# A change to a kernel

A Trainium2 kernel in raw Bass. Each change is traced through the code before it is run; then its result is given, and at the end why.

## The inputs

From the reference program:

~~~python
kernel_name = 'mk_lm_tower_d1_tok_ids1024_r4_e086c0'
~~~

The reference program's inputs, by name, type and shape:

~~~text
x: int32 [4, 2048]
L0_tok_emb_0: float32 [5000, 256]
L0_tok_proj_0: float32 [256, 256]
L0_tok_emb_1: float32 [5000, 64]
L0_tok_proj_1: float32 [256, 64]
L0_tok_emb_2: float32 [15000, 16]
L0_tok_proj_2: float32 [256, 16]
L0_tok_emb_3: float32 [7000, 4]
L0_tok_proj_3: float32 [256, 4]
L0_attn_Wq: float32 [256, 256]
L0_attn_Wk: float32 [256, 256]
L0_attn_Wv: float32 [256, 256]
L0_attn_Wo: float32 [256, 256]
L0_attn_fmq_w: float32 [32, 32]
L0_attn_fmq_b: float32 [32]
L0_attn_fmk_w: float32 [32, 32]
L0_attn_fmk_b: float32 [32]
L0_attn_rms_w: float32 [32]
L0_ffn_router_prob: float32 [4, 512, 4]
L0_ffn_norm_w: float32 [256]
L0_ffn_norm_b: float32 [256]
L0_ffn_q_w: float32 [256, 256]
L0_ffn_q_b: float32 [256]
L0_ffn_k_w: float32 [256, 256]
L0_ffn_k_b: float32 [256]
L0_ffn_v_w: float32 [256, 256]
L0_ffn_v_b: float32 [256]
L0_ffn_o_w: float32 [256, 256]
L0_ffn_o_b: float32 [256]
~~~

## The kernel

This version passes the check below. Parts that the changes do not touch are left out, as marked.

~~~python
import concourse.bass as bass
from concourse import mybir
from contextlib import ExitStack
import numpy as np
F32 = mybir.dt.float32
F32R = mybir.dt.float32r
I32 = mybir.dt.int32
ALU = mybir.AluOpType
ACT = mybir.ActivationFunctionType
AX = mybir.AxisListType
P = 128
B, T, D, H, E = 4, 2048, 256, 8, 4
DH = D // H
KD = D // P
NB = T // E
TB = NB // P
CUT = [0, 5000, 10000, 25000, 32000]
DE = [256, 64, 16, 4]
ECOL = [0, 256, 320, 336, 340]
TAIL = ECOL[4] - 256
EPS = 1e-5
QSCALE = float(2 * DH) ** -0.5
PAIRS = H // 2
NK = [2, 1, 1, 1]
MK = [[128, 128], [128], [64], [32]]
NKSUM = [0, 2, 3, 4, 5]
class Chain:
    def __init__(self, eng, sem, base=0):
        self.eng, self.sem, self.base, self.k = eng, sem, base, 0
    def link(self, ins):
        self.k += 1
        ins.then_inc(self.sem, 1)
        self.eng.wait_ge(self.sem, self.base + self.k)
def token_stage(nc, a, scr):
    ctx = ExitStack()
    with ctx:
        def sb(name, shape, dt=F32):
            return ctx.enter_context(nc.sbuf_tensor(name, shape, dt))
        sems = {}
        def sem(name):
            if name not in sems:
                sems[name] = ctx.enter_context(nc.semaphore("s1_" + name))
            return sems[name]
        bank = [ctx.enter_context(nc.psum_tensor(f"tb{i}", [P, 512], F32)) for i in range(8)]
# ... lines 45 to 69 left out
        index = sb("index", [P, 4, B * T // P], I32)
# ... lines 71 to 103 left out
        with nc.Block() as block:
            @block.sync
            def _(sp):
                def load(dst, src):
                    sp.dma_start(dst, src).then_inc(sem("loaded"), 16)
                n = 0
                rows = lambda w: w.rearrange("(k p) n -> p k n", p=P)
                sp.wait_ge(sem("zeroed"), 3)
                for dst, src in [(tokens[:, :], a["tokens"]),
                                 (proj_t[:, 0:2, :], rows(a["proj_0_t"])),
                                 (proj_t[0:64, 2, :], a["proj_1_t"]),
                                 (proj_t[64:80, 2, :], a["proj_2_t"]),
                                 (proj_t[80:84, 2, :], a["proj_3_t"]),
                                 (wq_rows[:, :, :], rows(a["Wq"])), (wk_rows[:, :, :], rows(a["Wk"])),
                                 (wv_t[:, :, :], rows(a["Wv_t"])), (wo_t[:, :, :], rows(a["Wo_t"])),
                                 (fq_t[:, :, :], rows(a["q_w_t"])), (fk_t[:, :, :], rows(a["k_w_t"])),
                                 (fv_t[:, :, :], rows(a["v_w_t"])),
                                 (fv_b[:, :], a["v_b"].rearrange("(a n) -> a n", a=1).broadcast_to([P, D]))]:
                    load(dst, src)
                    n += 1
                for dst, src in [(fq_b, "q_b"), (fk_b, "k_b"), (nw, "norm_w"), (nb, "norm_b")]:
                    for k in range(KD):
                        load(dst[:, k:k + 1], a[src][k * P:(k + 1) * P].rearrange("(p a) -> p a", a=1))
                        n += 1
                for j in range(4):
                    rows32 = slice(DH * j, DH * j + DH)
                    load(rms_col[rows32, :], a["rms_w"].rearrange("(p a) -> p a", a=1))
                    load(bq_feat[rows32, :], a["fmq_b"].rearrange("(p a) -> p a", a=1))
                    load(bk_feat[rows32, :], a["fmk_b"].rearrange("(p a) -> p a", a=1))
                    n += 3
                assert n == 33
                for j in range(4):
                    rows32 = slice(DH * j, DH * j + DH)
                    sp.dma_start(fm_q[rows32, j, 0, :], a["fmq_w_t"]).then_inc(sem("fm_loaded"), 16)
                    sp.dma_start(fm_k[rows32, j, 0, :], a["fmk_w_t"]).then_inc(sem("fm_loaded"), 16)
            @block.gpsimd
            def _(pool):
                pool.memset(ident[:, :], 0.0).then_inc(sem("const"), 1)
                pool.memset(mask[:, :, :], 1.0).then_inc(sem("const"), 1)
                pool.memset(minus_half[:, :], -0.5)
                pool.wait_ge(sem("const"), 2)
                pool.affine_select(out=ident[:, :], in_=ident[:, :], compare_op=ALU.not_equal, fill=1.0,
                                   base=0, pattern=[[-1, P]], channel_multiplier=1).then_inc(sem("const"), 1)
                pool.affine_select(out=mask[:, :, :], in_=mask[:, :, :], compare_op=ALU.is_ge, fill=0.0,
                                   base=0, pattern=[[0, 4], [1, P]], channel_multiplier=-1)\
                    .then_inc(sem("const"), 1)
            @block.vector
            def _(dve):
                dve.memset(fm_q[:, :, :, :], 0.0).then_inc(sem("zeroed"), 1)
                dve.memset(fm_k[:, :, :, :], 0.0).then_inc(sem("zeroed"), 1)
                dve.memset(state[:, :, :], 0.0).then_inc(sem("zeroed"), 1)
                dve.wait_ge(sem("loaded"), 33 * 16)
                dve.wait_ge(sem("fm_loaded"), 8 * 16)
                c = Chain(dve, sem("setup_dve"))
                for fm in (fm_q, fm_k):
                    c.link(dve.tensor_scalar(fm[:, :, 1, :], fm[:, :, 0, :], -1.0, None, ALU.mult))
                for b in (bq_feat, bk_feat):
                    for r in (DH, 3 * DH):
                        c.link(dve.tensor_scalar(b[r:r + DH, :], b[r:r + DH, :], -1.0, None, ALU.mult))
                for k in range(KD):
                    c.link(dve.tensor_scalar(wo_s[:, k, :], wo_t[:, k, :], rms_col[:, 0:1], QSCALE,
                                             ALU.mult, ALU.mult))
                for i in range(4):
                    c.link(dve.tensor_scalar(lower[:, :], tokens[:, :], float(CUT[i]), 0.0,
                                             ALU.subtract, ALU.max))
                    c.link(dve.tensor_scalar(index[:, i, :], lower[:, :], float(CUT[i + 1] - CUT[i] - 1), None,
                                             ALU.min))
                    c.link(dve.tensor_scalar(lower[:, :], tokens[:, :], float(CUT[i]), None, ALU.is_ge))
                    c.link(dve.tensor_scalar(member[:, i, :], tokens[:, :], float(CUT[i + 1]), None, ALU.is_lt))
                    c.link(dve.tensor_tensor(member[:, i, :], member[:, i, :], lower[:, :], ALU.mult))
                for k in range(KD):
                    dve.wait_ge(sem("feat_w"), k + 1)
                    dve.tensor_copy(wq_feat[:, k, :], bank[2 * k][:, :])
                    dve.tensor_copy(wk_feat[:, k, :], bank[2 * k + 1][:, :])
            @block.tensor
            def _(pe):
                pe.wait_ge(sem("setup_dve"), 2)
                for k in range(KD):
                    for j in range(KD):
                        pe.matmul(bank[2 * k][:, j * 256:j * 256 + 256], wq_rows[:, j, k * P:k * P + P],
                                  fm_q[:, :, :, :].rearrange("p a b c -> p (a b c)"), start=True, stop=True)
                        last = pe.matmul(bank[2 * k + 1][:, j * 256:j * 256 + 256],
                                         wk_rows[:, j, k * P:k * P + P],
                                         fm_k[:, :, :, :].rearrange("p a b c -> p (a b c)"),
                                         start=True, stop=True)
                    last.then_inc(sem("feat_w"), 1)
        LINKS = 64
        with nc.Block() as block:
            @block.gpsimd
            def _(pool):
                tables = [a[f"emb_{i}"] for i in range(4)]
                def gather(f, par, tiles):
                    for tile in tiles:
                        for i in range(4):
                            pool.indirect_dma_start(
                                emb[:, par, tile, ECOL[i]:ECOL[i + 1]], None, tables[i],
                                bass.IndirectOffsetOnAxis(ap=idx_blk[:, par, i, tile:tile + 1], axis=0),
                            ).then_inc(sem(f"gathered{par}"), 16)
                def power(k, width, dst, count):
                    pool.wait_ge(sem("var_ready"), count)
                    pool.tensor_tensor(dst, k, minus_half[:, 0:width], ALU.pow).then_inc(sem("rstd_ready"), 1)
                pool.wait_ge(sem("indexed"), 2)
                gather(0, 0, range(TB))
                gather(1, 1, range(TB))
                power(veps[:, :], TB, rstd[:, :], 1)
                def body(t, last):
                    for e in range(E):
                        n = 4 * t + e
                        fwd = not (last and e == E - 1)
                        fwd2 = not (last and e >= E - 2)
                        if fwd:
                            power(veps[:, :], TB, rstd[:, :], 4 * n + 2)
                        if fwd2:
                            gather(n + 2, e % 2, (0, 1))
                        c = 1 if fwd else 0
                        power(ss[:, :], TB * H, rrms[:, :], 4 * n + 2 + c)
                        if fwd2:
                            gather(n + 2, e % 2, (2, 3))
                        power(veps[:, :], TB, rstd[:, :], 4 * n + 3 + c)
                        power(veps[:, :], TB, rstd[:, :], 4 * n + 4 + c)
                with pool.Fori(0, B - 1) as t:
                    body(t, False)
                body(B - 1, True)
            @block.sync
            def _(sp):
                def body(t):
                    for e in range(E):
                        n = 4 * t + e
                        sp.wait_ge(sem("resid_ready"), n + 1)
                        sp.dma_start(scr["resid"][bass.ds(n, 1)].rearrange("a p t d -> (a p) t d"),
                                     resid[:, :, :]).then_inc(sem("resid_stored"), 16)
                        for j in range(4):
                            sp.wait_ge(sem("hi_ready"), 4 * n + j + 1)
                            sp.dma_start(scr["hi"][bass.ds(4 * t + 2 * (j % 2) + j // 2, 1), :, e * NB:e * NB + NB]
                                         .rearrange("a p c -> (a p) c"), hi[:, j, :].bitcast(F32))\
                                .then_inc(sem("hi_stored"), 16)
                            sp.wait_ge(sem("lo_ready"), 4 * n + j + 1)
                            sp.dma_start(scr["lo"][bass.ds(4 * t + 2 * (j % 2) + j // 2, 1), :, e * NB:e * NB + NB]
                                         .rearrange("a p c -> (a p) c"), lo[:, j, :].bitcast(F32))\
                                .then_inc(sem("lo_stored"), 16)
                        sp.wait_ge(sem("v2_ready"), n + 1)
                        for k in range(KD):
                            sp.dma_start(scr["v"][bass.ds(8 * t + 4 * k + e, 1)].rearrange("a p t d -> (a p) t d"),
                                         v2[:, :, k * P:k * P + P]).then_inc(sem("v2_stored"), 16)
                with sp.Fori(0, B - 1) as t:
                    body(t)
                body(B - 1)
                sp.wait_ge(sem("resid_stored"), 16 * 4 * B)
                sp.wait_ge(sem("hi_stored"), 64 * 4 * B)
                sp.wait_ge(sem("lo_stored"), 64 * 4 * B)
                sp.wait_ge(sem("v2_stored"), 32 * 4 * B)
            @block.tensor
            def _(pe):
                def front_a(f, par, first):
                    pe.wait_ge(sem("masked"), f + 1)
                    if not first:
# ... lines 260 to 278 left out
                def front_c(f):
                    pe.wait_ge(sem("x1_ready"), f + 1)
                    for k in range(KD):
# ... lines 282 to 284 left out
                        mm.then_inc(sem("x1_t_done"), 1)
                def front_d(f, first):
                    pe.wait_ge(sem("x1_t_act"), f + 1)
                    pe.wait_ge(sem("x1_t_dve"), f + 1)
# ... lines 289 to 297 left out
                    for half in range(2):
# ... lines 299 to 304 left out
                        mm.then_inc(sem("v_done"), 1)
                def chunk_scores(n, e, c, first):
                    par = e % 2
                    if c == 0:
# ... lines 309 to 395 left out
                front_d(0, True)
                def body(t, last):
                    for e in range(E):
                        n = 4 * t + e
# ... lines 400 to 426 left out
            def _(act):
                def front_a(f):
                    act.wait_ge(sem("emb_t_done"), 3 * f + 1)
                    act.copy(emb_t[:, 0, :], bank[0][:, :])
                    act.wait_ge(sem("emb_t_done"), 3 * f + 2)
                    act.copy(emb_t[:, 1, :], bank[1][:, :]).then_inc(sem("emb_t_act"), 1)
                def front_b(f, par):
                    for half in range(2):
                        act.wait_ge(sem("h_done"), 2 * f + half + 1)
                        act.mul(h_sb[:, par, 2 * half:2 * half + 2, :].rearrange("p a b -> p (a b)"),
                                bank[half][:, :], float(D) ** 0.5).then_inc(sem("h_ready"), 1)
                def front_c(f):
                    act.wait_ge(sem("x1_t_done"), 2 * f + 1)
                    act.copy(x1_t[:, 0, :], bank[0][:, :]).then_inc(sem("x1_t_act"), 1)
                def front_d(f, par):
                    for j in range(2 * PAIRS):
                        act.wait_ge(sem("y_done"), 8 * f + j + 1)
                        feat, b = (feat_q, bq_feat) if j < PAIRS else (feat_k, bk_feat)
                        act.activation(feat[:, par, j % PAIRS, :], bank[j % 3][:, :], ACT.Exp,
                                       bias=b[:, 0:1]).then_inc(sem("exp_done"), 1)
                def keys(n, c):
                    act.wait_ge(sem("k_tok_done"), 4 * n + c + 1)
                    act.copy(k_tok[:, c % 2, :], bank[3][:, :]).then_inc(sem("k_tok_ready"), 1)
                def outputs(n, c):
                    act.wait_ge(sem("o_done"), 4 * n + c + 1)
                    act.copy(o_sb[:, c, :], bank[6][:, 0:D]).then_inc(sem("o_ready"), 1)
                def back_f(n):
                    act.wait_ge(sem("o_nt_done"), 2 * n + 1)
                    act.copy(o_nt[:, 0, :], bank[4][:, :]).then_inc(sem("o_nt_act"), 1)
                def back_h(n, t, e):
                    for k, m in enumerate(MK[e]):
                        act.wait_ge(sem("xn_t_done"), 5 * t + NKSUM[e] + k + 1)
                        act.activation(xn_t[0:m, k, :], bank[4 + k][0:m, :], ACT.Identity,
                                       scale=nw[0:m, k:k + 1], bias=nb[0:m, k:k + 1])\
                            .then_inc(sem("xn_t_ready"), 1)
                def back_i(n):
                    for j, bk in enumerate((3, 5, 6, 7)):
                        act.wait_ge(sem("qk_done"), 4 * n + j + 1)
                        b = fq_b if j < 2 else fk_b
                        act.activation(hi[:, j, :], bank[bk][:, :], ACT.Identity,
                                       bias=b[:, j % 2:j % 2 + 1]).then_inc(sem("hi_ready"), 1)
# ... lines 468 to 470 left out
                front_d(0, 0)
                def body(t, last):
                    for e in range(E):
                        n = 4 * t + e
# ... lines 475 to 500 left out
            def _(dve):
                def layernorm(c, out, src, count):
# ... lines 503 to 511 left out
                    dve.scalar_tensor_tensor(veps[:, :], both[:, 1, :], 0.25, both[:, 2, :],
                                             ALU.mult, ALU.add).then_inc(sem("var_ready"), 1)
                    dve.wait_ge(sem("rstd_ready"), count)
                    for tile in range(TB):
# ... lines 516 to 518 left out
                def index_block(f, par):
                    dve.tensor_copy(idx_blk[:, par, :, :], index[:, :, bass.ds(4 * f, 4)])\
                        .then_inc(sem("indexed"), 1)
# ... lines 522 to 528 left out
                def front_a2(f):
                    dve.wait_ge(sem("emb_t_done"), 3 * f + 3)
                    dve.tensor_copy(emb_t[0:TAIL, 2, :], bank[2][0:TAIL, :]).then_inc(sem("emb_t_dve"), 1)
                def front_b(c, f, par, count):
                    dve.wait_ge(sem("h_ready"), 2 * f + 2)
                    layernorm(c, x1, h_sb[:, par], count).then_inc(sem("x1_ready"), 1)
                def front_c(f):
                    dve.wait_ge(sem("x1_t_done"), 2 * f + 2)
                    dve.tensor_copy(x1_t[:, 1, :], bank[1][:, :]).then_inc(sem("x1_t_dve"), 1)
                def front_d(f, par):
                    for half in range(2):
                        dve.wait_ge(sem("v_done"), 2 * f + half + 1)
                        ins = dve.tensor_copy(v_sb[:, par, 2 * half:2 * half + 2, :]
                                              .rearrange("p a b -> p (a b)"), bank[(8 + half) % 3][:, :])
                    ins.then_inc(sem("v_ready"), 1)
                def scores(n, e, c):
                    for g in range(2):
                        dve.wait_ge(sem("attn_done"), 8 * n + 2 * c + g + 1)
                        dve.tensor_tensor(attn_t[:, 4 * g:4 * g + 4, :],
                                          bank[4 + g][:, :].rearrange("p (h c) -> p h c", h=4),
                                          mask[:, :, :], ALU.mult).then_inc(sem("attn_ready"), 1)
                def new_state(n, e, c):
                    dve.wait_ge(sem("state_done"), 4 * n + c + 1)
                    ps = bank[7][:, 0:D].rearrange("p (a b) -> p a b", a=PAIRS)
                    dve.tensor_tensor(state[0:64, :, 0:DH], state[0:64, :, 0:DH], ps[0:64, :, 0:DH], ALU.add)
                    dve.tensor_tensor(state[64:128, :, DH:64], state[64:128, :, DH:64],
                                      ps[64:128, :, DH:64], ALU.add).then_inc(sem("state_ready"), 1)
                def squares(chain, n, c):
                    dve.wait_ge(sem("o_ready"), 4 * n + c + 1)
                    chain.link(dve.tensor_tensor(o_sq[:, c, :], o_sb[:, c, :], o_sb[:, c, :], ALU.mult))
                    return dve.tensor_reduce(ss[:, c * H:c * H + H],
                                             o_sq[:, c, :].rearrange("p (h d) -> p h d", h=H), AX.X, ALU.add)
# ... lines 561 to 568 left out
                def back_f(n):
                    dve.wait_ge(sem("o_nt_done"), 2 * n + 2)
                    dve.tensor_copy(o_nt[:, 1, :], bank[5][:, :]).then_inc(sem("o_nt_dve"), 1)
# ... lines 572 to 604 left out
                base = chain.k
                def body(t, last):
                    chain = Chain(dve, sem("dve_order"), base + LINKS * t)
                    for e in range(E):
# ... lines 609 to 631 left out
                        squares(chain, n, 2)
                        scores(n, e, 3)
                        if fwd:
                            front_c(n + 1)
# ... lines 636 to 645 left out
                        dve.wait_ge(sem("v2_stored"), 32 * (n + 1))
                    if not last:
                        assert chain.k == LINKS, chain.k
                with dve.Fori(0, B - 1) as t:
                    body(t, False)
                body(B - 1, True)
def attention_stage(nc, a, scr):
    KT = T // P
    QB = T // 512
    SCALE = float(D) ** -0.5
    RING = 8
    BY_PE = [5, 7, 10, 12, 14, 15]
    BY_POOL = [k for k in range(KT) if k not in BY_PE]
    NADD = len(BY_POOL) - 1
    HEADS = B * H
    U = 4
    NMAX = KT * QB
    MAX_TILES = 14
    ROWS = 3 * DH
    NEG = ROWS + 2
    max_end = [min(NMAX, -(-NMAX * (kt + 1) // MAX_TILES)) for kt in range(KT)]
    seq, seq_last = [], []
    for kt in range(KT):
        for j in range(QB):
            seq.append(("scores", kt, j))
            seq_last.append(("scores", kt, j))
        for r in range(QB):
            if kt == next(k for k in range(KT) if max_end[k] >= KT * (r + 1)) + 1:
                seq.append(("maxima", r))
    NU = len(seq)
    assert NU == KT * QB + QB
    def last_in_bank(i):
        return max(p for p in range(NU) if p % 3 == i % 3)
    ctx = ExitStack()
    with ctx:
        def sb(name, shape, dt=F32):
            return ctx.enter_context(nc.sbuf_tensor(name, shape, dt))
        sems = {}
        def sem(name):
            if name not in sems:
                sems[name] = ctx.enter_context(nc.semaphore("s2_" + name))
            return sems[name]
        bank = [ctx.enter_context(nc.psum_tensor(f"ab{i}", [P, 512], F32)) for i in range(8)]
        max_bank, score_bank, out_bank, sum_bank = bank[0:3], bank[3:6], bank[6], bank[7]
        qs = [sb(f"qs{i}", [P, T], F32R) for i in range(U)]
        ks = [sb(f"ks{i}", [P, T], F32R) for i in range(U)]
        vs = [sb(f"vs{i}", [P, KT, DH]) for i in range(U)]
        probs = sb("probs", [P, RING, T])
        prob_sum = sb("prob_sum", [P, 2, T])
        ones = sb("ones", [P, DH])
        ident2 = sb("ident2", [P, P])
        one_rows = sb("one_rows", [2, T])
        part_max = sb("part_max", [P, 2, KT, QB])
        neg_max = sb("neg_max", [P, 2, KT])
        neg = sb("neg", [P, 2, KT, 2], F32R)
        o_raw = sb("o_raw", [P, 512])
        inv_sum = sb("inv_sum", [P, 512])
        o_out = sb("o_out", [P, 512])
        with nc.Block() as block:
            @block.vector
            def _(dve):
                dve.memset(ones[:, :], 1.0)
                dve.memset(one_rows[:, :], 1.0).then_inc(sem("one_rows"), 1)
                dve.wait_ge(sem("one_rows"), 1)
                for u in range(U):
                    dve.tensor_copy(ks[u][ROWS:NEG, :], one_rows[:, :])
            @block.gpsimd
            def _(pool):
                pool.memset(ident2[:, :], 0.0).then_inc(sem("zero"), 1)
                pool.wait_ge(sem("zero"), 1)
                pool.affine_select(out=ident2[:, :], in_=ident2[:, :], compare_op=ALU.not_equal, fill=1.0,
                                   base=0, pattern=[[-1, P]], channel_multiplier=1)
        def turns(run):
            def all_turns(eng):
                run(0, 0, 0, False)
                with eng.Fori(0, (HEADS - U) // U) as t:
                    for u in range(1, U + 1):
                        run(4 * t + u, t, u, False)
                for u in range(1, U):
                    t = HEADS // U - 1
                    run(4 * t + u, t, u, u == U - 1)
            return all_turns
        with nc.Block() as block:
            @block.sync
            def _(sp):
                def load(t, u):
                    cols = slice(DH * u, DH * u + DH)
                    for dst, part, kind in ((qs[u][0:32, :], "hi", 0), (qs[u][32:64, :], "hi", 0),
                                            (qs[u][64:96, :], "lo", 0), (ks[u][0:32, :], "hi", 1),
                                            (ks[u][32:64, :], "lo", 1), (ks[u][64:96, :], "hi", 1)):
                        sp.dma_start(dst.bitcast(F32), scr[part][bass.ds(2 * t + kind, 1), cols, :]
                                     .rearrange("a p c -> (a p) c")).then_inc(sem(f"qk_loaded{u}"), 16)
                    for e in range(E):
                        sp.dma_start(vs[u][:, TB * e:TB * e + TB, :],
                                     scr["v"][bass.ds(4 * t + e, 1), :, :, cols]
                                     .rearrange("a p t d -> (a p) t d")).then_inc(sem(f"v_loaded{u}"), 16)
                def store(g, t, u):
                    sp.wait_ge(sem("out_ready"), g + 1)
                    for j in range(QB):
                        sp.dma_start(scr["attn"][bass.ds(4 * t + j, 1), DH * u:DH * u + DH, :]
                                     .rearrange("a d q -> (a d) q"), o_out[DH * j:DH * j + DH, :])\
                            .then_inc(sem("out_stored"), 16)
                def turn(g, t, u, last):
                    if isinstance(g, int) and g == 0:
                        return
                    if not (isinstance(t, int) and t == HEADS // U - 1):
                        sp.wait_ge(sem("pv_done"), KT * g)
                        load(t + 1, u - 1)
                    store(g - 1, t, u - 1)
                for u in range(U):
                    load(0, u)
                turns(turn)(sp)
                store(HEADS - 1, HEADS // U - 1, U - 1)
                sp.wait_ge(sem("out_stored"), 16 * QB * HEADS)
            @block.tensor
            def _(pe):
                def max_unit(g, u, i, first):
                    if i >= 3:
                        pe.wait_ge(sem("max_reduced"), NMAX * g + i - 2)
                    elif not first:
                        p = max(p for p in range(NMAX) if p % 3 == i)
                        pe.wait_ge(sem("max_reduced"), NMAX * (g - 1) + p + 1)
                    qt, j = i // QB, i % QB
                    pe.matmul(max_bank[i % 3][:, :], qs[u][0:ROWS, qt * P:qt * P + P],
                              ks[u][0:ROWS, j * 512:j * 512 + 512], start=True, stop=True)\
                        .then_inc(sem("max_done"), 1)
                def maxima(g, r, out):
                    pe.wait_ge(sem("neg_ready"), QB * g + r + 1)
                    for q in range(4):
                        mm = pe.transpose(out[0:2, q * P:q * P + P],
                                          neg[:, r % 2, 4 * r + q, :].bitcast(F32), ident2[:, :])
                    mm.then_inc(sem("unit_done"), 1)
                def total(g, par):
                    pe.wait_ge(sem("pool_added"), NADD * (g + 1))
                    for j in range(QB):
                        mm = pe.matmul(sum_bank[DH * j:DH * j + DH, :], ones[:, :],
                                       prob_sum[:, par, j * 512:j * 512 + 512], start=False, stop=True)
                    mm.then_inc(sem("sum_done"), 1)
                def sem_base(g):
                    return QB + NU * g
                def turn(g, t, u, last):
                    first = isinstance(g, int) and g == 0
                    order = seq_last if last else seq
                    made = 0
                    if not last:
                        pe.wait_ge(sem(f"qk_loaded{(u + 1) % U}"), 96 * (t + (u + 1) // U + 1))
                    pe.wait_ge(sem("unit_emptied"), sem_base(g))
                    for i, unit in enumerate(order):
                        out = score_bank[i % 3]
                        if unit[0] == "scores":
                            kt, j = unit[1], unit[2]
                            if not last:
                                goal = (max_end[kt - 1] if kt else 0)
                                goal += (max_end[kt] - goal) * (j + 1) // QB
                                while made < goal:
                                    max_unit(g + 1, (u + 1) % U, made, False)
                                    made += 1
                        if i >= 3:
                            pe.wait_ge(sem("unit_emptied"), sem_base(g) + i - 2)
                        elif not first:
                            pe.wait_ge(sem("unit_emptied"), sem_base(g) - NU + last_in_bank(i) + 1)
                        if unit[0] == "maxima":
                            maxima(g + 1, unit[1], out)
                            continue
                        pe.matmul(out[:, :], ks[u % U][0:NEG, kt * P:kt * P + P],
                                  qs[u % U][0:NEG, j * 512:j * 512 + 512], start=True, stop=True)\
                            .then_inc(sem("unit_done"), 1)
                        if j == 2 and kt >= 1:
                            values_at(g, t, u, kt - 1, first)
                        if j == 2 and kt == 0 and not first:
                            values_at(g - 1, t, u - 1, KT - 1, False)
                        if j == 3 and kt == 2 and not first:
                            total(g - 1, (u - 1) % 2)
                def values_at(g, t, u, kt, first):
                    s_list = seq_last if (isinstance(g, int) and g == HEADS - 1) else seq
                    s = s_list.index(("scores", kt, QB - 1))
                    pe.wait_ge(sem("unit_emptied"), sem_base(g) + s + 1)
                    if kt == 0:
                        pe.wait_ge(sem(f"v_loaded{u % U}"), 64 * (t + u // U + 1))
                        if not first:
                            pe.wait_ge(sem("o_copied"), g)
                    for j in range(QB):
                        mm = pe.matmul(out_bank[DH * j:DH * j + DH, :], vs[u % U][:, kt, :],
                                       probs[:, kt % RING, j * 512:j * 512 + 512],
                                       start=(kt == 0), stop=(kt == KT - 1))
                    mm.then_inc(sem("pv_done"), 1)
                    if kt in BY_PE:
                        if kt == BY_PE[0] and not first:
                            pe.wait_ge(sem("sum_inverted"), g)
                        for j in range(QB):
                            pe.matmul(sum_bank[DH * j:DH * j + DH, :], ones[:, :],
                                      probs[:, kt % RING, j * 512:j * 512 + 512],
                                      start=(kt == BY_PE[0]), stop=False)
                pe.wait_ge(sem("qk_loaded0"), 96)
                for r in range(QB):
                    for i in range(KT * r, KT * r + KT):
                        max_unit(0, 0, i, True)
                    if r == 3:
                        pe.wait_ge(sem("unit_emptied"), 1)
                    maxima(0, r, score_bank[(NU - QB + r) % 3])
                turns(turn)(pe)
                values_at(HEADS - 1, HEADS // U - 1, U - 1, KT - 1, False)
                total(HEADS - 1, (HEADS - 1) % 2)
            @block.scalar
            def _(act):
                def maxima_rows(src, u, r, count):
                    act.wait_ge(sem("unit_done"), count)
                    act.copy(qs[u % U][ROWS:NEG, r * 512:r * 512 + 512], src[0:2, :])\
                        .then_inc(sem("unit_emptied"), 1)
                def turn(g, t, u, last):
                    first = isinstance(g, int) and g == 0
                    for i, unit in enumerate(seq_last if last else seq):
                        count = QB + NU * g + i + 1
                        if unit[0] == "maxima":
                            maxima_rows(score_bank[i % 3], u + 1, unit[1], count)
                            continue
                        kt, j = unit[1], unit[2]
                        old = (kt - RING) % KT
                        if j == 0 and old in BY_POOL:
                            adds = max(BY_POOL.index(old), 1)
                            if kt >= RING:
                                act.wait_ge(sem("pool_added"), NADD * g + adds)
                            elif not first:
                                act.wait_ge(sem("pool_added"), NADD * (g - 1) + adds)
                        act.wait_ge(sem("unit_done"), count)
                        act.activation(probs[:, kt % RING, j * 512:j * 512 + 512], score_bank[i % 3][:, :],
                                       ACT.Exp, scale=SCALE).then_inc(sem("unit_emptied"), 1)
                for r in range(QB):
                    maxima_rows(score_bank[(NU - QB + r) % 3], 0, r, r + 1)
                turns(turn)(act)
            @block.gpsimd
            def _(pool):
                def turn(g, t, u, last):
                    acc = prob_sum[:, u % 2, :]
                    for n in range(1, len(BY_POOL)):
                        kt = BY_POOL[n]
                        s = (seq_last if last else seq).index(("scores", kt, QB - 1))
                        pool.wait_ge(sem("unit_emptied"), QB + NU * g + s + 1)
                        other = probs[:, BY_POOL[0] % RING, :] if n == 1 else acc
                        pool.tensor_tensor(acc, other, probs[:, kt % RING, :], ALU.add)\
                            .then_inc(sem("pool_added"), 1)
                        pool.wait_ge(sem("pool_added"), NADD * g + n)
                turns(turn)(pool)
            @block.vector
            def _(dve):
                def reduce_unit(g, i):
                    qt, j = i // QB, i % QB
                    r = qt // 4
                    dve.wait_ge(sem("max_done"), NMAX * g + i + 1)
                    dve.tensor_reduce(part_max[:, r % 2, qt, j:j + 1], max_bank[i % 3][:, :], AX.X, ALU.max)\
                        .then_inc(sem("max_reduced"), 1)
                    if i % KT == KT - 1:
                        c = Chain(dve, sem("dve_order"), 2 * (QB * g + r))
                        dve.wait_ge(sem("max_reduced"), NMAX * g + i + 1)
                        cols = slice(4 * r, 4 * r + 4)
                        c.link(dve.tensor_reduce(neg_max[:, r % 2, cols], part_max[:, r % 2, cols, :], AX.X,
                                                 ALU.max, negate=True))
                        c.link(dve.tensor_copy(neg[:, r % 2, cols, 0], neg_max[:, r % 2, cols]))
                        dve.tensor_tensor(neg[:, r % 2, cols, 1], neg_max[:, r % 2, cols],
                                          neg[:, r % 2, cols, 0].bitcast(F32), ALU.subtract)\
                            .then_inc(sem("neg_ready"), 1)
                def copy_out(g):
                    dve.wait_ge(sem("pv_done"), KT * (g + 1))
                    dve.tensor_copy(o_raw[:, :], out_bank[:, :]).then_inc(sem("o_copied"), 1)
                def normalise(g):
                    dve.wait_ge(sem("sum_done"), g + 1)
                    dve.reciprocal(inv_sum[:, :], sum_bank[:, :]).then_inc(sem("sum_inverted"), 1)
                    dve.wait_ge(sem("sum_inverted"), g + 1)
                    dve.tensor_tensor(o_out[:, :], o_raw[:, :], inv_sum[:, :], ALU.mult)\
                        .then_inc(sem("out_ready"), 1)
                def turn(g, t, u, last):
                    first = isinstance(g, int) and g == 0
                    for kt in range(KT):
                        if not last:
                            for i in range(max_end[kt - 1] if kt else 0, max_end[kt]):
                                reduce_unit(g + 1, i)
                        if kt == 0 and not first:
                            copy_out(g - 1)
                        if kt == 3 and not first:
                            normalise(g - 1)
                    if not first:
                        dve.wait_ge(sem("out_stored"), 16 * QB * g)
                for i in range(NMAX):
                    reduce_unit(0, i)
                turns(turn)(dve)
                copy_out(HEADS - 1)
                normalise(HEADS - 1)
def output_stage(nc, a, scr, out):
    ctx = ExitStack()
    with ctx:
        def sb(name, shape, dt=F32):
            return ctx.enter_context(nc.sbuf_tensor(name, shape, dt))
        sems = {}
        def sem(name):
            if name not in sems:
                sems[name] = ctx.enter_context(nc.semaphore("s3_" + name))
            return sems[name]
        bank = [ctx.enter_context(nc.psum_tensor(f"ob{i}", [P, 2, D], F32)) for i in range(8)]
        w_t = sb("ow_t", [P, KD, D])
# ... lines 945 to 948 left out
        with nc.Block() as block:
            @block.sync
            def _(sp):
                sp.dma_start(w_t[:, :, :], a["o_w_t"].rearrange("(k p) n -> p k n", p=P))\
                    .then_inc(sem("weights"), 16)
                sp.dma_start(bias[:, :], a["o_b"].rearrange("(a n) -> a n", a=1).broadcast_to([P, D]))\
                    .then_inc(sem("weights"), 16)
                def load(b, e):
                    for k, m in enumerate(MK[e]):
                        sp.dma_start(attn[e][0:m, k, :], scr["attn"][bass.ds(8 * b + 4 * k + e, 1), 0:m, :]
                                     .rearrange("a d q -> (a d) q")).then_inc(sem(f"attn_loaded{e}"), 16)
                    sp.dma_start(res[e][:, :, :], scr["resid"][bass.ds(4 * b + e, 1)]
                                 .rearrange("a p t d -> (a p) t d")).then_inc(sem(f"res_loaded{e}"), 16)
                for e in range(E):
                    load(0, e)
                with sp.Fori(0, B - 1) as b:
                    for e in range(E):
                        sp.wait_ge(sem(f"stored{e}"), 16 * (b + 1))
                        load(b + 1, e)
            @block.scalar
            def _(act):
                with act.Fori(0, B) as b:
                    for e in range(E):
                        act.wait_ge(sem("sum_ready"), 4 * b + e + 1)
                        act.dma_start(rows[bass.ds(4 * b + e, 1)].rearrange("a p t d -> (a p) t d"),
                                      res[e][:, :, :]).then_inc(sem(f"stored{e}"), 16)
                for e in range(E):
                    act.wait_ge(sem(f"stored{e}"), 16 * B)
            @block.tensor
            def _(pe):
                pe.wait_ge(sem("weights"), 32)
                def body(b, first):
                    for e in range(E):
                        m = D >> e
                        pe.wait_ge(sem(f"attn_loaded{e}"), 16 * NK[e] * (b + 1))
                        if not first:
                            pe.wait_ge(sem("sum_ready"), 4 * b + e - 3)
                        for tile in range(TB):
                            for k, mk in enumerate(MK[e]):
                                mm = pe.matmul(bank[2 * e + tile // 2][:, tile % 2, 0:m],
                                               attn[e][0:mk, k, tile * P:tile * P + P], w_t[0:mk, k, 0:m],
                                               start=(k == 0), stop=(k == NK[e] - 1))
                        mm.then_inc(sem("proj_done"), 1)
                body(0, True)
                with pe.Fori(1, B) as b:
                    body(b, False)
            @block.vector
            def _(dve):
                dve.wait_ge(sem("weights"), 32)
                with dve.Fori(0, B) as b:
                    for e in range(E):
                        m = D >> e
                        dve.wait_ge(sem(f"res_loaded{e}"), 16 * (b + 1))
                        dve.tensor_tensor(res[e][:, :, 0:m], res[e][:, :, 0:m],
                                          bias[:, 0:m].unsqueeze(1).broadcast_to([P, TB, m]), ALU.add)\
                            .then_inc(sem("biased"), 1)
                        dve.wait_ge(sem("biased"), 4 * b + e + 1)
                        dve.wait_ge(sem("proj_done"), 4 * b + e + 1)
                        for half in range(2):
                            x = res[e][:, 2 * half:2 * half + 2, 0:m]
                            ins = dve.tensor_tensor(x, bank[2 * e + half][:, :, 0:m], x, ALU.add)
                        ins.then_inc(sem("sum_ready"), 1)
def build(nc, a, out):
    def scratch(name, shape):
        return nc.dram_tensor(name, shape, F32, kind="Internal").ap()
# ... lines 1014 to 1023 left out
_ARRAYS = {
# ... lines 1025 to 1035 left out
def kernel(**inputs):
# ... lines 1037 to 1040 left out
    for name, source in _ARRAYS.items():
# ... lines 1042 to 1049 left out
        aps[name] = nc.dram_tensor("in_" + name, x.shape, mybir.dt.from_np(x.dtype), kind="ExternalInput").ap()
    out = nc.dram_tensor("out_0", (B, T, D), F32, kind="ExternalOutput").ap()
# ... lines 1052 to 1055 left out
~~~

## The check

Each version is built for the chip and then run in the instruction-level simulator with its race detector on. The run must end, and the outputs must be finite and agree with the reference within bounds. A version can fail by a data race, a semaphore race, a deadlock, NaN or inf, wrong values, a read of memory that it has not written, or a refusal by the build. The simulator fills memory that was never written with NaN and refuses most reads of bytes that still belong to an earlier tile.

## Change 1, to the kernel above

~~~diff
--- before.py
+++ after.py
@@ -654,13 +654,14 @@
     QB = T // 512
     SCALE = float(D) ** -0.5
     RING = 8
-    BY_PE = [5, 7, 10, 12, 14, 15]
+    BY_PE = [6, 9, 11, 13, 15]
     BY_POOL = [k for k in range(KT) if k not in BY_PE]
     NADD = len(BY_POOL) - 1
     HEADS = B * H
     U = 4
     NMAX = KT * QB
-    MAX_TILES = 14
+    MAX_TILES = 15
+    ORDER = "SAVASASAPS"
     ROWS = 3 * DH
     NEG = ROWS + 2
     max_end = [min(NMAX, -(-NMAX * (kt + 1) // MAX_TILES)) for kt in range(KT)]
@@ -669,9 +670,9 @@
         for j in range(QB):
             seq.append(("scores", kt, j))
             seq_last.append(("scores", kt, j))
-        for r in range(QB):
-            if kt == next(k for k in range(KT) if max_end[k] >= KT * (r + 1)) + 1:
-                seq.append(("maxima", r))
+            for r in range(QB):
+                if j == 1 and kt == next(k for k in range(KT) if max_end[k] >= KT * (r + 1)) + 1:
+                    seq.append(("maxima", r))
     NU = len(seq)
     assert NU == KT * QB + QB
     def last_in_bank(i):
@@ -699,7 +700,10 @@
         neg_max = sb("neg_max", [P, 2, KT])
         neg = sb("neg", [P, 2, KT, 2], F32R)
         o_raw = sb("o_raw", [P, 512])
-        inv_sum = sb("inv_sum", [P, 512])
+        sums_t = sb("sums_t", [P, 512])
+        inv = sb("inv", [P, 512 // DH])
+        inv_wide = sb("inv_wide", [P, 512 // DH, DH])
+        inv_rows = sb("inv_rows", [P, 512])
         o_out = sb("o_out", [P, 512])
         with nc.Block() as block:
             @block.vector
@@ -783,42 +787,8 @@
                     mm.then_inc(sem("sum_done"), 1)
                 def sem_base(g):
                     return QB + NU * g
-                def turn(g, t, u, last):
-                    first = isinstance(g, int) and g == 0
-                    order = seq_last if last else seq
-                    made = 0
-                    if not last:
-                        pe.wait_ge(sem(f"qk_loaded{(u + 1) % U}"), 96 * (t + (u + 1) // U + 1))
-                    pe.wait_ge(sem("unit_emptied"), sem_base(g))
-                    for i, unit in enumerate(order):
-                        out = score_bank[i % 3]
-                        if unit[0] == "scores":
-                            kt, j = unit[1], unit[2]
-                            if not last:
-                                goal = (max_end[kt - 1] if kt else 0)
-                                goal += (max_end[kt] - goal) * (j + 1) // QB
-                                while made < goal:
-                                    max_unit(g + 1, (u + 1) % U, made, False)
-                                    made += 1
-                        if i >= 3:
-                            pe.wait_ge(sem("unit_emptied"), sem_base(g) + i - 2)
-                        elif not first:
-                            pe.wait_ge(sem("unit_emptied"), sem_base(g) - NU + last_in_bank(i) + 1)
-                        if unit[0] == "maxima":
-                            maxima(g + 1, unit[1], out)
-                            continue
-                        pe.matmul(out[:, :], ks[u % U][0:NEG, kt * P:kt * P + P],
-                                  qs[u % U][0:NEG, j * 512:j * 512 + 512], start=True, stop=True)\
-                            .then_inc(sem("unit_done"), 1)
-                        if j == 2 and kt >= 1:
-                            values_at(g, t, u, kt - 1, first)
-                        if j == 2 and kt == 0 and not first:
-                            values_at(g - 1, t, u - 1, KT - 1, False)
-                        if j == 3 and kt == 2 and not first:
-                            total(g - 1, (u - 1) % 2)
-                def values_at(g, t, u, kt, first):
-                    s_list = seq_last if (isinstance(g, int) and g == HEADS - 1) else seq
-                    s = s_list.index(("scores", kt, QB - 1))
+                def values(g, t, u, kt, first):
+                    s = (seq_last if u == U - 1 and isinstance(g, int) else seq).index(("scores", kt, QB - 1))
                     pe.wait_ge(sem("unit_emptied"), sem_base(g) + s + 1)
                     if kt == 0:
                         pe.wait_ge(sem(f"v_loaded{u % U}"), 64 * (t + u // U + 1))
@@ -829,13 +799,60 @@
                                        probs[:, kt % RING, j * 512:j * 512 + 512],
                                        start=(kt == 0), stop=(kt == KT - 1))
                     mm.then_inc(sem("pv_done"), 1)
-                    if kt in BY_PE:
-                        if kt == BY_PE[0] and not first:
-                            pe.wait_ge(sem("sum_inverted"), g)
-                        for j in range(QB):
-                            pe.matmul(sum_bank[DH * j:DH * j + DH, :], ones[:, :],
-                                      probs[:, kt % RING, j * 512:j * 512 + 512],
-                                      start=(kt == BY_PE[0]), stop=False)
+                def sums(g, kt, first):
+                    if kt == BY_PE[0] and not first:
+                        pe.wait_ge(sem("sum_read"), g)
+                    for j in range(QB):
+                        mm = pe.matmul(sum_bank[DH * j:DH * j + DH, :], ones[:, :],
+                                       probs[:, kt % RING, j * 512:j * 512 + 512],
+                                       start=(kt == BY_PE[0]), stop=False)
+                    mm.then_inc(sem("tile_summed"), 1)
+                def turn(g, t, u, last):
+                    first = isinstance(g, int) and g == 0
+                    order = seq_last if last else seq
+                    made = [0]
+                    def max_units(goal):
+                        while not last and made[0] < goal:
+                            max_unit(g + 1, (u + 1) % U, made[0], False)
+                            made[0] += 1
+                    def through(unit):
+                        i = order.index(unit)
+                        if i >= 3:
+                            pe.wait_ge(sem("unit_emptied"), sem_base(g) + i - 2)
+                        elif not first:
+                            pe.wait_ge(sem("unit_emptied"), sem_base(g) - NU + last_in_bank(i) + 1)
+                        return score_bank[i % 3]
+                    if not last:
+                        pe.wait_ge(sem(f"qk_loaded{(u + 1) % U}"), 96 * (t + (u + 1) // U + 1))
+                    for kt in range(KT):
+                        made_before = max_end[kt - 1] if kt else 0
+                        a = j = 0
+                        for step in ORDER:
+                            if step == "A":
+                                a += 1
+                                max_units(min(made_before + a, max_end[kt]))
+                            elif step == "S":
+                                if kt == 0 and j == 0:
+                                    pe.wait_ge(sem("unit_emptied"), sem_base(g))
+                                out = through(("scores", kt, j))
+                                pe.matmul(out[:, :], ks[u % U][0:NEG, kt * P:kt * P + P],
+                                          qs[u % U][0:NEG, j * 512:j * 512 + 512], start=True, stop=True)\
+                                    .then_inc(sem("unit_done"), 1)
+                                i = order.index(("scores", kt, j)) + 1
+                                if i < len(order) and order[i][0] == "maxima":
+                                    maxima(g + 1, order[i][1], through(order[i]))
+                                j += 1
+                            elif step == "V" and kt >= 1:
+                                values(g, t, u, kt - 1, first)
+                            elif step == "V" and not first:
+                                values(g - 1, t, u - 1, KT - 1, False)
+                            elif step == "P" and kt - 1 in BY_PE:
+                                sums(g, kt - 1, first)
+                            elif step == "P" and kt == 0 and not first:
+                                sums(g - 1, KT - 1, False)
+                            elif step == "P" and kt == 2 and not first:
+                                total(g - 1, (u - 1) % 2)
+                        max_units(max_end[kt])
                 pe.wait_ge(sem("qk_loaded0"), 96)
                 for r in range(QB):
                     for i in range(KT * r, KT * r + KT):
@@ -844,7 +861,8 @@
                         pe.wait_ge(sem("unit_emptied"), 1)
                     maxima(0, r, score_bank[(NU - QB + r) % 3])
                 turns(turn)(pe)
-                values_at(HEADS - 1, HEADS // U - 1, U - 1, KT - 1, False)
+                values(HEADS - 1, HEADS // U - 1, U - 1, KT - 1, False)
+                sums(HEADS - 1, KT - 1, False)
                 total(HEADS - 1, (HEADS - 1) % 2)
             @block.scalar
             def _(act):
@@ -852,9 +870,20 @@
                     act.wait_ge(sem("unit_done"), count)
                     act.copy(qs[u % U][ROWS:NEG, r * 512:r * 512 + 512], src[0:2, :])\
                         .then_inc(sem("unit_emptied"), 1)
+                def copy_out(g):
+                    act.wait_ge(sem("pv_done"), KT * (g + 1))
+                    act.copy(o_raw[:, :], out_bank[:, :]).then_inc(sem("o_copied"), 1)
+                def spread(g):
+                    act.wait_ge(sem("inv_ready"), g + 1)
+                    act.copy(inv_wide[:, :, :], inv[:, :].unsqueeze(2).broadcast_to([P, 512 // DH, DH]))\
+                        .then_inc(sem("inv_spread"), 1)
                 def turn(g, t, u, last):
                     first = isinstance(g, int) and g == 0
                     for i, unit in enumerate(seq_last if last else seq):
+                        if unit == ("scores", 0, 3) and not first:
+                            copy_out(g - 1)
+                        if unit == ("scores", 4, 0) and not first:
+                            spread(g - 1)
                         count = QB + NU * g + i + 1
                         if unit[0] == "maxima":
                             maxima_rows(score_bank[i % 3], u + 1, unit[1], count)
@@ -873,6 +902,9 @@
                 for r in range(QB):
                     maxima_rows(score_bank[(NU - QB + r) % 3], 0, r, r + 1)
                 turns(turn)(act)
+                act.wait_ge(sem("out_ready"), HEADS - 1)
+                copy_out(HEADS - 1)
+                spread(HEADS - 1)
             @block.gpsimd
             def _(pool):
                 def turn(g, t, u, last):
@@ -904,14 +936,17 @@
                         dve.tensor_tensor(neg[:, r % 2, cols, 1], neg_max[:, r % 2, cols],
                                           neg[:, r % 2, cols, 0].bitcast(F32), ALU.subtract)\
                             .then_inc(sem("neg_ready"), 1)
-                def copy_out(g):
-                    dve.wait_ge(sem("pv_done"), KT * (g + 1))
-                    dve.tensor_copy(o_raw[:, :], out_bank[:, :]).then_inc(sem("o_copied"), 1)
+                def invert(g):
+                    dve.wait_ge(sem("sum_done"), g + 1)
+                    dve.transpose(sums_t[:, :], sum_bank[:, :]).then_inc(sem("sum_read"), 1)
+                    dve.wait_ge(sem("sum_read"), g + 1)
+                    dve.reciprocal(inv[:, :], sums_t[:, 0:512:DH]).then_inc(sem("inv_ready"), 1)
                 def normalise(g):
-                    dve.wait_ge(sem("sum_done"), g + 1)
-                    dve.reciprocal(inv_sum[:, :], sum_bank[:, :]).then_inc(sem("sum_inverted"), 1)
-                    dve.wait_ge(sem("sum_inverted"), g + 1)
-                    dve.tensor_tensor(o_out[:, :], o_raw[:, :], inv_sum[:, :], ALU.mult)\
+                    dve.wait_ge(sem("inv_spread"), g + 1)
+                    dve.transpose(inv_rows[:, :], inv_wide[:, :, :].rearrange("p a b -> p (a b)"))\
+                        .then_inc(sem("inv_back"), 1)
+                    dve.wait_ge(sem("inv_back"), g + 1)
+                    dve.tensor_tensor(o_out[:, :], o_raw[:, :], inv_rows[:, :], ALU.mult)\
                         .then_inc(sem("out_ready"), 1)
                 def turn(g, t, u, last):
                     first = isinstance(g, int) and g == 0
@@ -919,16 +954,16 @@
                         if not last:
                             for i in range(max_end[kt - 1] if kt else 0, max_end[kt]):
                                 reduce_unit(g + 1, i)
-                        if kt == 0 and not first:
-                            copy_out(g - 1)
-                        if kt == 3 and not first:
+                        if kt == 2 and not first:
+                            invert(g - 1)
+                        if kt == 5 and not first:
                             normalise(g - 1)
                     if not first:
                         dve.wait_ge(sem("out_stored"), 16 * QB * g)
                 for i in range(NMAX):
                     reduce_unit(0, i)
                 turns(turn)(dve)
-                copy_out(HEADS - 1)
+                invert(HEADS - 1)
                 normalise(HEADS - 1)
 def output_stage(nc, a, scr, out):
     ctx = ExitStack()
~~~

### Trace

1. The hunks in order.
   - Constants: BY_PE becomes [6,9,11,13,15], MAX_TILES 15, and ORDER is new.
   - `seq`: each maxima unit moves to follow ("scores", kt, 1).
   - Buffers: `inv_sum` goes. `sums_t` [128,512], `inv` [128,16], `inv_wide` [128,16,32] and `inv_rows` [128,512] come.
   - PE: `turn` is rewritten and `values_at` becomes `values`. `sums` is split off with semaphores `sum_read` and `tile_summed`. The tail gains `sums(HEADS - 1, KT - 1, False)`.
   - ACT: gains `copy_out` (out_bank to o_raw, `o_copied`) and `spread` (inv to inv_wide, `inv_spread`).
   - DVE: `invert` and a new `normalise` use `inv_ready` and `inv_back`, at kt 2 and 5.

2. Constants. ceil(64(kt+1)/15) gives max_end = 5, 9, 13, 18, 22, 26, 30, 35, 39, 43, 47, 52, 56, 60, 64, 64. The thresholds 16, 32, 48, 64 fall at kt 3, 7, 11, 14, so the maxima stand at kt 4, 8, 12, 15. NU = 64+4 = 68, so the assertion holds. BY_POOL = [0,1,2,3,4,5,7,8,10,12,14] and NADD = 10.

3. Does PE issue match `seq`? ORDER issues S0, S1, then maxima when `order[i][0] == "maxima"`, then S2, S3. ACT walks `seq` in the same order, and unit i uses bank i%3 on both. `through` waits for sem_base+i-2, which covers unit i-3, the previous user of that bank. For i<3, `last_in_bank` is 66, 67, 65; the kt=0, j=0 wait on sem_base(g) already covers everything before. In the last turn `seq_last` has no maxima, so indices are 4kt+j on both engines.

4. Max units. At kt=0 the A steps make units 0..3 and the closing `max_units(max_end[kt])` makes unit 4. DVE reduces 0..4 in its kt=0. Unit 0 of a new turn waits for old unit 63; unit 3 waits for one new reduction. At kt=14 units 60..63 are made, and none at kt=15. The counts agree.

5. Could maxima wait on something not yet issued? At kt=4 r=0 needs unit 15, made at kt=3. At kt=15 r=3 needs unit 63, made at kt=14. ACT's row copy raises `unit_emptied`, and the next head's first score waits for sem_base(g), so rows 96:98 are written. `neg[r%2]` is rewritten only after older transposes: unit 47 is made at kt=11, after maxima 0 at kt=4, and unit 31 at kt=7, after the previous r=3. Closed.

6. `values` chooses `seq_last` when `u == U - 1 and isinstance(g, int)`. Ints occur at g=0 (u=0) and the tail u=1..3, where u=3 is head 31. The call for the previous head at u=3 passes u=2, which gives `seq`, right for head 30. In Fori u=4, the previous u is 3 but g is an expression, so `seq` again. Correct.

7. Probs ring. Tile 6 is summed at kt=7, 9 at 10, 11 at 12, 13 at 14, and 15 at kt=0 of the next turn. Slot reuse comes at kt+8, and its scores matmul is issued later on PE. The Trainium skill's tensor engine page says MATMULs start and complete in program order, so `unit_done` shows the reads done. For pool tiles, ACT waits `adds`: kt=15 with old 7 waits for 6 adds; next turn kt=6 with old 14 waits for 10. Add n reads BY_POOL[n], so these counts suffice.

8. sum_bank. The first `sums` at kt=7 uses start=True on four separate quadrants after `sum_read` >= g. Tile 15 accumulates at next kt=0, and `total` with stop=True runs at kt=2 (kt-1=1 is not in BY_PE, so the elif is reached). DVE transposes after `sum_done`, and the next start waits for that transpose. No engine pair meets in the bank.

9. Is there a cycle? At kt=2 PE has made 13 units by P, exactly what DVE reduces before `invert(g-1)`. `total` waits only for pool adds of head g-1, whose exponentials are done. PE unit 16 at kt=3 waits for 14 reductions, the last of which follows `invert`. ACT `spread` before (4,0) needs `inv_ready` from that invert. DVE `normalise` after unit 25 needs `inv_spread`; PE makes units 22..25 once ACT passes (4,0). `copy_out` before (0,3) needs `pv_done` 16g, raised by V at kt=0 before S1. `values(g,...,0)` at kt=1 needs `o_copied` g. All move forward.

10. Values of the inverse. sum_bank row 32j+s, column 32b+r holds S(j,32b+r) for every s, because `ones` has 32 columns. DVE transposes 32×32 blocks, so sums_t[32j+r, 32b+s] is that sum. Stride 32 picks one per block, giving inv [128,16]. Spread over 32 and transposed back, inv_rows[32j+s, 32b+r] = 1/S(j,32b+r), the layout of o_raw. Each buffer is fully written before its read, and every DVE read-after-write has a wait (`sum_read`, `inv_back`).

11. o_raw moved from DVE to ACT. Can copy_out(g-1) overwrite while normalise(g-2) reads? normalise(g-2) precedes DVE's unit 26 onward in turn g-1. PE waits for those reductions before tile 15's values of head g-1, and ACT waits `pv_done`. VectorE is FIFO, so a waited increment of a later reduction covers that read. For head 31 there are no such units in turn 31; `act.wait_ge(sem("out_ready"), HEADS - 1)` closes it. The read in normalise waits `inv_spread`, raised by ACT after the copy in its FIFO; for ordinary heads PE has also waited `o_copied` before `total`.

12. Other reuse. `inv` is rewritten after DVE has waited `inv_spread`. `inv_wide` is rewritten after `inv_ready`, which follows `inv_back`. `o_out` and `inv_rows` wait through `out_stored`. Loads into head g-1's buffers wait `pv_done` 16g, and `sums` reads only probs and ones.

13. Operands. ACT reads out_bank and writes SBUF; its broadcast is a stride-zero read. DVE transposes fp32 with dimensions 128 and 512, multiples of 32; one input comes from PSUM, which VectorE may read. The Trainium skill describes the block transpose but does not state a limit on an fp32 PSUM source. SBUF grows by 4160 bytes to about 172 KiB of about 208.

14. Tail. PE does values 15, sums 15, total. ACT waits out_ready 31, then copies and spreads. DVE inverts and normalises, and SP's last store waits out_ready 32. Every count is reached.

15. No fault follows from the printed lines. The riskiest new access is ACT's write of o_raw, closed by `pv_done` behind DVE's reductions and by the out_ready wait at the end. The residual risk is the builder's view of the fp32 transpose. The forecast is that the version passes.

Verdict before the run: it passes the check (chance of passing: 87 in 100).

### Result

The version passed the check.

## Why change 1 passed

A near version failed with a data race:

~~~text
RaceCondition: Single-core race (core 0)
WRITE(o_raw) without proper synchronization with prior op READ(o_raw) which is DVE instruction #4041, but this WRITE is only synchronized with DVE instructions through #4039.
Prior Instruction I-14399 : DVE TensorTensor wait:S[s2_inv_back]>=31 out=[dt.float32@o_out_set:[[512, 128], [1, 512]]] in=[dt.float32@o_raw_set:[[512, 128], [1, 512]], dt.float32@inv_rows_set:[[512, 128], [1, 512]]] op=AluOpType.mult  update:S[s2_out_ready]++1
Current Instruction I-12013 : ACT TensorCopy wait:S[s2_pv_done]>=512 out=[dt.float32@o_raw_set:[[512, 128], [1, 512]]] in=[dt.float32@ab6_set:[[512, 128], [1, 512]]]  update:S[s2_o_copied]++1
~~~

From that version to this one:

~~~diff
--- before.py
+++ after.py
@@ -903,4 +903,5 @@
                     maxima_rows(score_bank[(NU - QB + r) % 3], 0, r, r + 1)
                 turns(turn)(act)
+                act.wait_ge(sem("out_ready"), HEADS - 1)
                 copy_out(HEADS - 1)
                 spread(HEADS - 1)
~~~

The easiest place to break was `o_raw` for the last head. Before the change DVE both wrote it in `copy_out` and read it in `normalise`. Now ACT writes it, so it is ACT that must be ordered after the previous head's DVE read.

In ordinary turns that ordering comes indirectly. `normalise(g-2)` sits at kt 5 of turn g-1, ahead of DVE's reductions from unit 26. PE waits for later reductions (unit 29 waits for 27), and only later issues the tile-15 values whose `pv_done` ACT awaits.

Turn 31 is `last`: it has no max units, so this path is missing for `normalise(30)`. The near version's message shows exactly that. The ACT write waits only for `s2_pv_done` >= 512 = 16 × 32. The DVE multiply carrying `s2_inv_back` >= 31 reads `o_raw`. ACT is ordered with DVE only through #4039, while the read is #4041; #4039 is likely the reciprocal that `spread(30)` awaited.

The single added line, `act.wait_ge(sem("out_ready"), HEADS - 1)`, waits for 31, the count that `normalise(30)` raises with that multiply. The rule comes from the message: a write must be synchronised with the prior read, and being ordered with an earlier instruction of that engine does not suffice. What a chip would do with the near version is not run.

The trace in hindsight. The forecast was right. Step 11 decided it: it followed the DVE-to-ACT move of `o_raw`, found that turn 31 has no reductions to order the copy, and closed it with the `out_ready` wait for 31, the line the near version lacked. Recounted: max_end, NU = 68, the 13 units at kt 2, the 10 pool adds and the 4160 bytes (6208 added, 2048 removed) agree with the code. The result settles step 13's doubt for the builder and simulator: the fp32 block transpose from `sum_bank` was accepted and gave right values. The simulator pass leaves its behaviour on a chip open. No deciding line was left out.

To carry over. When a buffer's writer moves to another engine than its reader, check the wait that orders each overwrite with the previous read separately in the last turn, where the work that ordered it indirectly may be skipped.
